# A change to a kernel

A Trainium2 kernel in raw Bass. Each change is traced through the code before it is run; then its result is given, and at the end why.

## The inputs

From the reference program:

~~~python
kernel_name = 'mk_adaln_attn_ffn_d4_seqx_r8_a2a9c1'
~~~

The reference program's inputs, by name, type and shape:

~~~text
x: float32 [4, 256, 256]
fside_BxSxS_0: float32 [4, 256, 256]
cond_512: float32 [4, 64]
L0_cond_w: float32 [256]
L0_cond_u: float32 [256]
L0_attn_w_qkv: float32 [256, 768]
L0_attn_b_qkv: float32 [768]
L0_attn_w_out: float32 [256, 256]
L0_attn_b_out: float32 [256]
L0_cond2_w: float32 [256]
L0_cond2_u: float32 [256]
L0_ffn_gate_w: float32 [16, 256]
L0_ffn_w13: float32 [16, 352, 256]
L0_ffn_w2: float32 [16, 256, 176]
L0_ffn_sw13: float32 [704, 256]
L0_ffn_sw2: float32 [256, 352]
L1_cond_w: float32 [256]
L1_cond_u: float32 [256]
L1_attn_key: float32 [2, 256, 256]
L1_attn_value: float32 [2, 256, 256]
L1_attn_Wqkv: float32 [768, 256]
L1_attn_Wproj: float32 [256, 256]
L1_attn_bproj: float32 [256]
L1_cond2_w: float32 [256]
L1_cond2_u: float32 [256]
L1_ffn_router_w: float32 [8, 256]
L1_ffn_gate_w: float32 [8, 176, 256]
L1_ffn_up_w: float32 [8, 176, 256]
L1_ffn_down_w: float32 [8, 256, 176]
L2_cond_w: float32 [256]
L2_cond_u: float32 [256]
L2_attn_A: float32 [256, 64]
L2_attn_B: float32 [256, 64]
L2_attn_C_w: float32 [256, 256]
L2_attn_C_b: float32 [256]
L2_attn_D_w: float32 [256, 256]
L2_attn_D_b: float32 [256]
L2_attn_log_delta: float32 [256]
L2_cond2_w: float32 [256]
L2_cond2_u: float32 [256]
L2_ffn_w_gate: float32 [1024, 256]
L2_ffn_w_up: float32 [1024, 256]
L2_ffn_w_down: float32 [256, 1024]
L2_ffn_ln_weight: float32 [1024]
L3_cond_w: float32 [256]
L3_cond_u: float32 [256]
L3_attn_Wq: float32 [256, 512]
L3_attn_Wk: float32 [256, 256]
L3_attn_Wv: float32 [256, 256]
L3_attn_Wo: float32 [512, 256]
L3_cond2_w: float32 [256]
L3_cond2_u: float32 [256]
L3_ffn_Wg: float32 [8, 256, 256]
L3_ffn_Wu: float32 [8, 256, 256]
L3_ffn_Wd: float32 [8, 256, 256]
L3_ffn_Ga: float32 [2, 256, 64]
L3_ffn_Gb: float32 [2, 64, 256]
L3_ffn_Ua: float32 [2, 256, 64]
L3_ffn_Ub: float32 [2, 64, 256]
L3_ffn_Da: float32 [2, 256, 64]
L3_ffn_Db: float32 [2, 64, 256]
L3_ffn_Wr: float32 [256, 8]
L3_ffn_temperature: float32 [1]
~~~

## The kernel

This version passes the check below. Parts that the changes do not touch are left out, as marked.

~~~python
from contextlib import ExitStack
import numpy as np
import concourse.bass as bass
from concourse import mybir
F32 = mybir.dt.float32
F32R = mybir.dt.float32r
BF16 = mybir.dt.bfloat16
ALU = mybir.AluOpType
ACT = mybir.ActivationFunctionType
AX = mybir.AxisListType
P = 128
B, T, C = 4, 256, 256
N = B * T
KC = C // P
HALF = N // 2
HEADS, SLOT = 16, 32
GROUPS = HEADS * SLOT // P
# ... lines 18 to 34 left out
def build(nc, io, out):
    ctx = ExitStack()
    with ctx:
# ... lines 38 to 41 left out
        banks = ctx.enter_context(nc.psum_tensor("bank", [P, 8, 512], F32))
        bank = [banks[:, i, :] for i in range(8)]
        x = sb("x", [P, KC, N])
        work = sb("work", [P, 4, N])
        h = work[:, 0:2, :]
# ... lines 47 to 53 left out
        cond_bc = work[:, 3, 0:B * 64].rearrange("p (b d) -> p b d", b=B)
# ... lines 55 to 64 left out
        ident_bf = sb("ident_bf", [P, P], BF16)
        negmask = sb("negmask", [P, 3 * P], BF16)
        starts = sb("starts", [P, 3 * 64])
        one_row = sb("one_row", [1, P])
        rope = work[:, 0, 0:2 * T].rearrange("p (i t) -> p i t", i=2)
# ... lines 70 to 80 left out
        v_sb = sb("v_sb", [P, 2, HEADS * SLOT])
# ... lines 82 to 92 left out
        act_m = work[:, 2, :].rearrange("p (h t) -> p h t", h=2)
        act_a = work[:, 3, :].rearrange("p (h t) -> p h t", h=2)
# ... lines 95 to 109 left out
        sum_cols = sb("sum_cols", [P, GROUPS, SLOT])
# ... lines 111 to 120 left out
        y_sb = v_sb[:, 0, 0:C]
# ... lines 122 to 142 left out
        slot_v = sem("slot_v")
# ... lines 144 to 269 left out
        misc_in = sem("misc_in")
# ... lines 271 to 275 left out
        def setup_sp(sp):
# ... lines 277 to 281 left out
            sp.dma_start(bias_attn[:, :], io["attn_bias"]).then_inc(misc_in, 16)
            sp.dma_start(rope, io["rope"][:, 0:2, :]).then_inc(misc_in, 16)
            sp.dma_start(bias_v[:, :], io["L0_bias_v"].unsqueeze(0).to_broadcast([P, C])).then_inc(misc_in, 16)
# ... lines 285 to 301 left out
        def lora_sp(sp, e):
            sp.dma_start(lora_sb, io["lora"][e]).then_inc(lora_in, 16)
            for f in range(2):
                sp.dma_start(w_raw[:, f, :], io["L3_w"][2 * e + f]).then_inc(lora_raw[f], 16)
        def lora_out_sp(sp, e):
            sp.wait_ge(lora_add, 10 * e + 10)
            for f in range(2):
                sp.dma_start(lora_dram[2 * e + f], w_raw[:, f, :]).then_inc(lora_out, 16)
            sp.wait_ge(lora_out, 32 * e + 32)
        def setup_pool(pool):
            pool.memset(ident[:, :], 0.0).then_inc(const_p, 1)
            pool.memset(ident_bf[:, :], 0.0).then_inc(const_p, 1)
            pool.memset(negmask[:, :], 0.0).then_inc(const_p, 1)
            pool.memset(sum_cols[:, :, :], 0.0).then_inc(const_p, 1)
            pool.memset(starts[:, :], 1.0).then_inc(const_p, 1)
            pool.memset(half_c[:, :], -0.5).then_inc(const_p, 1)
            pool.memset(magic_c[:, 0:1], MAGIC).then_inc(const_p, 1)
            pool.memset(magic_c[:, 1:2], -MAGIC).then_inc(const_p, 1)
            pool.memset(floor_c[:, 0:1], -1e-8).then_inc(const_p, 1)
            pool.memset(floor_c[:, 1:2], 1e-8).then_inc(const_p, 1)
            pool.memset(sum_rows[:, :, :], 0.0).then_inc(const_p, 1)
            pool.memset(sum_pick[:, :, :], 0.0).then_inc(const_p, 1)
            pool.memset(one_row[:, :], 1.0).then_inc(const_p, 1)
            pool.memset(wkv_d[:, :, T::T + 1], 0.0).then_inc(const_p, 1)
            pool.wait_ge(const_p, 14)
            pool.memset(starts[:, 0:128:16], 0.0).then_inc(const_p, 1)
            pool.memset(starts[:, 128:192:8], 0.0).then_inc(const_p, 1)
            for m in (ident, ident_bf):
                pool.affine_select(out=m[:, :], in_=m[:, :], compare_op=ALU.not_equal, fill=1.0, base=0,
                                   pattern=[[-1, P]], channel_multiplier=1).then_inc(const_p, 1)
            for at in (0, 2 * P):
                m = negmask[:, at:at + P]
                pool.affine_select(out=m, in_=m, compare_op=ALU.is_ge, fill=NEG, base=0,
                                   pattern=[[-1, P]], channel_multiplier=1).then_inc(const_p, 1)
            for g in range(GROUPS):
                pool.memset(sum_cols[:, g, g::GROUPS], 1.0).then_inc(const_p, 1)
                split = sum_rows[:, g, :].rearrange("p (j d) -> p j d", d=SLOT)
                pool.affine_select(out=split, in_=split, compare_op=ALU.not_equal, fill=1.0, base=-g,
                                   pattern=[[-SLOT, P // SLOT], [0, SLOT]], channel_multiplier=1).then_inc(const_p, 1)
                split = sum_pick[:, g, g::GROUPS].rearrange("p (j i) -> p j i", j=P // SLOT)
# ... lines 342 to 347 stand in the diff
                tok = slice(b * T, b * T + T)
                pool.wait_ge(setup_a, 7 + b)
                if b == 1:
                    pool.wait_ge(g_done, 1)
                pool.tensor_tensor(ekv[:, :, b, :], ek[:, :, b, :], side[:, :, tok], ALU.mult).then_inc(const_p, 1)
        def ternary_abs_act(act, i, half):
            if half == 0:
                act.wait_ge(wq_in, 16 * i + 16)
            act.activation(wq_flat[i][:, half * N:half * N + N], wq_raw[:, half * N:half * N + N], ACT.Abs,
                           accum_out=wq_stat[:, i, 2 + half:3 + half]).then_inc(wq_abs, 1)
        def ternary_scale_dve(dve, i):
            at = 7 * i
            dve.wait_ge(wq_back, 16 * i + 16)
            dve.tensor_reduce(wq_stat[:, i, 0:1], wq_rows, AX.X, ALU.add).then_inc(wq_step, 1)
            dve.wait_ge(wq_step, at + 1)
            dve.tensor_scalar(wq_stat[:, i, 1:2], wq_stat[:, i, 0:1], 1.0 / (C * L2I), 1e-5, ALU.mult, ALU.max).then_inc(wq_step, 1)
            dve.wait_ge(wq_step, at + 2)
            dve.reciprocal(wq_stat[:, i, 2:3], wq_stat[:, i, 1:2]).then_inc(wq_step, 1)
        def ternary_round_dve(dve, i, half):
            if half == 0:
                dve.wait_ge(wq_step, 7 * i + 3)
            w = wq_raw[:, half * N:half * N + N]
            dve.tensor_scalar(w, w, wq_stat[:, i, 2:3], MAGIC, ALU.mult, ALU.add).then_inc(wq_step, 1)
        def ternary_clip_dve(dve, i, half):
            dve.wait_ge(wq_step, 7 * i + 4 + half)
            w = wq_raw[:, half * N:half * N + N]
            dve.tensor_scalar(w, w, MAGIC + 1.0, MAGIC - 1.0, ALU.min, ALU.max).then_inc(wq_step, 1)
        def ternary_act(act, i, half):
            act.wait_ge(wq_step, 7 * i + 6 + half)
            a = act.activation(wq_flat[i][:, half * N:half * N + N], wq_raw[:, half * N:half * N + N], ACT.Identity,
                               bias=magic_c[:, 1:2])
            if half:
                a.then_inc(wq_done, 1)
        def setup_act(act):
            act.wait_ge(setup_v, 1)
            act.activation(ek[:, :, 0, :], ek[:, :, 0, :], ACT.Exp).then_inc(setup_a, 1)
            act.wait_ge(cond_in, 32)
            act.activation(ew[:, 0, :], wu[:, 0, :, :].rearrange("p c n -> p (c n)"), ACT.Exp).then_inc(setup_a, 1)
            act.wait_ge(setup_a, 2)
            act.activation(ew[:, 1, :], ew[:, 0, :], ACT.Exp, scale=-1.0).then_inc(setup_a, 1)
# ... lines 388 to 394 left out
            for half in range(2):
                tok = slice(half * HALF, half * HALF + HALF)
                act.activation(work[:, 2:4, tok], x[:, :, tok], ACT.Tanh, scale=0.5).then_inc(n_tanh, 1)
            act.preload_act_table_set("natural_log_exp_and_others")
            act.wait_ge(const_p, 10)
            inv_act(act, 0)
            act.wait_ge(setup_v, 10)
            act.activation(ekv[:, :, 0, :], ekv[:, :, 0, :], ACT.Identity, scale=gscale[:, 0, 0:1]).then_inc(setup_a, 1)
            act.wait_ge(wkv_ev, 1)
            values_act(act, 0)
            act.wait_ge(setup_v, 11)
            values_act(act, 1)
            act.activation(ek[:, :, 1:B, :], ek[:, :, 1:B, :], ACT.Exp).then_inc(setup_a, 1)
            values_act(act, 2)
            values_act(act, 3)
            decay_act(act, 1)
        def values_act(act, b):
            tok = slice(b * T, b * T + T)
            act.activation(side[:, :, tok], side[:, :, tok], ACT.Identity, scale=gscale[:, 0, b:b + 1]).then_inc(setup_a, 1)
        def setup_dve(dve):
            dve.wait_ge(side_in, 16)
            dve.tensor_scalar(ek[:, :, 0, :], side[:, :, 0:T], 30.0, None, ALU.min).then_inc(setup_v, 1)
            dve.wait_ge(cond_in, 32)
            dve.tensor_reduce(tf4[:, 0, :], cond_bc, AX.X, ALU.add).then_inc(setup_v, 1)
            dve.wait_ge(setup_a, 1)
            dve.tensor_tensor(ekv[:, :, 0, :], ek[:, :, 0, :], side[:, :, 0:T], ALU.mult).then_inc(setup_v, 1)
            dve.wait_ge(setup_a, 4)
            dve.tensor_scalar(tf4[:, 2, :], tf4[:, 1, :], 0.25, 0.75, ALU.mult, ALU.add).then_inc(setup_v, 1)
            dve.wait_ge(setup_v, 4)
            dve.tensor_tensor(decay[:, :, :].rearrange("p c (n b) -> p (c n) b", b=B),
                              ew[:, 1, :].unsqueeze(2).to_broadcast([P, KC * CONDS, B]),
                              tf4[:, 2, :].unsqueeze(1).to_broadcast([P, KC * CONDS, B]), ALU.mult).then_inc(setup_v, 1)
            dve.wait_ge(setup_v, 5)
            d, k = (t[:, :, :].rearrange("p c n -> p (c n)") for t in (decay, keep))
            dve.tensor_scalar(k, d, -1.0, 1.0, ALU.mult, ALU.add).then_inc(setup_v, 1)
            for ch in range(KC):
                scan_dve(dve, False, ch, 0)
                if ch == 0:
                    dve.wait_ge(setup_v, 6)
                    dve.scalar_tensor_tensor(out=k, in0=d, scalar=1.0, in1=k, op0=ALU.add, op1=ALU.mult).then_inc(setup_v, 1)
            for ch in range(KC):
                scan_dve(dve, True, ch, 0)
            dve.tensor_scalar(gscale[:, 0, :], tf4[:, 1, :], 0.05, 0.45, ALU.mult, ALU.add).then_inc(setup_v, 1)
            dve.tensor_scalar(gscale[:, 1, :], tf4[:, 1, :], -0.05, -0.45, ALU.mult, ALU.add).then_inc(setup_v, 1)
# ... lines 439 to 449 stand in the diff
            dve.wait_ge(side_rest, 16)
            dve.tensor_scalar(ek[:, :, 1:B, :], side[:, :, T:N].rearrange("p c (b t) -> p c b t", t=T), 30.0, None, ALU.min).then_inc(setup_v, 1)
        def lora_dve(dve, e, pieces=range(3)):
            if 0 in pieces:
                for f in range(2):
                    dve.wait_ge(lora_raw[f], 16 * (e + 1))
            for i in pieces:
                dve.wait_ge(lora_mm, 6 * e + 2 * i + 2)
                for n in (2 * i, 2 * i + 1):
                    if i < 2:
                        for f in range(2):
                            o = w_raw[:, f, n * P:n * P + P]
                            dve.tensor_tensor(o, lora_bank(e, n)[:, f * P:f * P + P], o, ALU.add).then_inc(lora_add, 1)
                    else:
                        o = w_raw[:, n - 4, 512:768]
                        dve.tensor_tensor(o, lora_bank(e, n), o, ALU.add).then_inc(lora_add, 1)
        def lora_pe(pe, e, pieces=range(3)):
            if 0 in pieces:
                pe.wait_ge(lora_in, 16 * (e + 1))
            for i in pieces:
                if e and i == 0:
                    pe.wait_ge(bit_q, 2)
                elif e:
                    pe.wait_ge(lora_add, 10 + 4 * i)
                for n in (2 * i, 2 * i + 1):
                    if i < 2:
                        a, b = (n // KC) * 2 * C, ((n // KC) * 2 + 1) * C
                        mm = pe.matmul(lora_bank(e, n), lora_at(a + n % KC * P, P), lora_at(b, C), start=True, stop=True)
                    else:
                        mm = pe.matmul(lora_bank(e, n), lora_at(4 * C + (n - 4) * P, P), lora_at(5 * C, C), start=True, stop=True)
                    mm.then_inc(lora_mm, 1)
        def lora_bank(e, n):
            return bank[7 if e else (1, 3, 2)[n // 2]][:, (n % 2) * C:(n % 2) * C + C]
        def lora_at(col, width):
            return lora_sb[:, col // 768, col % 768:col % 768 + width]
        attn_w = {l: sem(f"{l}_attn_w") for l in ("L0", "L0_out", "L1", "L3")}
        n_tanh = sem("n_tanh")
        n_gated = sem("n_gated")
        n_proj = sem("n_proj")
        n_copied = sem("n_copied")
# ... lines 490 to 501 left out
        n_ctx = sem("n_ctx")
# ... lines 503 to 508 left out
        class SoftmaxAttention:
# ... lines 510 to 512 left out
            def __init__(self, name, gate, units, x_ready, x_value, first, causal):
                self.name, self.gate, self.units = name, gate, units
                self.x_ready, self.x_value = x_ready, x_value
                self.first, self.causal = first, causal
# ... lines 517 to 522 left out
                self.tanh = work[:, 2:4, :] if causal else prob_mem[:, 0:2 * N].rearrange("p (k t) -> p k t", k=KC)
            def mixed(self, b):
                return attn_t if self.causal else work[:, b, :].rearrange("p (g t) -> p g t", t=T)
            def proj_pe(self, pe, b, n):
                f = self.first + b
# ... lines 528 to 543 left out
            def values_pe(self, pe, b):
                pe.wait_ge(n_added, 4 * (self.first + b) + 1)
# ... lines 546 to 550 left out
            def heads(self, p):
                return ((i, (2 * p + i) // 4, slice(SLOT * ((2 * p + i) % 4), SLOT * ((2 * p + i) % 4) + SLOT)) for i in range(2))
            def scores_pe(self, pe, b, p):
                f = self.first + b
# ... lines 555 to 558 left out
                if self.causal:
                    for i in range(2):
                        pe.matmul(bank[i][:, 0:384], ident_bf[:, :], negmask[:, :], start=True, stop=False)
# ... lines 562 to 566 left out
            def turn_pe(self, pe, b, g):
                f = self.first + b
                pe.wait_ge(n_maxed, 8 * f + 2 * g + 2)
                if g == 0:
                    pe.wait_ge(n_copied, 4 * f + 4)
                if g == 1:
                    pe.wait_ge(n_v_ready, f + 1)
                if g == 2 and b:
                    pe.wait_ge(n_normed, 2 * f - 1)
                if g == 3 and b:
                    if self.causal:
                        pe.wait_ge(n_x_done, f)
                    else:
                        pe.wait_ge(n_normed, 2 * f)
                if g >= 2 and b == 0:
                    pe.wait_ge(n_added, 4 * f + g)
                for q in range(2):
                    mm = pe.transpose(bank[7][:, q * P:q * P + P], self.maxes[:, g % 2, q, :], ident[:, :])
                mm.then_inc(n_turned, 1)
            def scores_t_pe(self, pe, b, g):
                i = 4 * (self.first + b) + g
                pe.wait_ge(n_added, i + 1)
                if i:
                    pe.wait_ge(n_exp, i)
                for k, q0, at in self.keys:
                    for j in range(4):
                        rows = slice(SLOT * j, SLOT * j + SLOT)
                        mm = pe.matmul(bank[2 + j][:, at:at + T - q0], qk[rows, GROUPS + g, k * P:k * P + P],
                                       qk[rows, g, q0:T], start=True, stop=True, tile_position=(SLOT * j, 0))
                mm.then_inc(n_scores_t, 1)
            def mix_pe(self, pe, b, g):
                f = self.first + b
                if self.causal:
                    pe.wait_ge(n_masked, 4 * f + g + 1)
                else:
                    pe.wait_ge(n_exp, 4 * f + g + 1)
                if g == 0:
                    pe.wait_ge(n_v_ready, f + 1)
                if g % 2 == 0 and 2 * f + g // 2:
                    pe.wait_ge(n_ctx, 2 * f + g // 2)
                p = self.p_t[g % 2]
                for k, q0, at in self.keys:
                    for j in range(4):
                        v0 = (4 * g + j) * SLOT
# ... lines 611 to 616 stand in the diff
                pe.wait_ge(n_added, 4 * f + 6 if b + 1 < B else 4 * f + 4)
                for g in range(GROUPS):
                    mm = pe.matmul(bank[7][:, 0:T], sum_pick[:, g, :], self.mixed(b)[:, g, :], start=(g == 0), stop=(g == GROUPS - 1))
                mm.then_inc(n_sums, 1)
            def spread_bank(self, b, half):
                return bank[6] if half and b + 1 == B else bank[7]
            def spread_pe(self, pe, b, half):
                f = self.first + b
                pe.wait_ge(n_inv, f + 1)
                if half and b + 1 < B:
                    pe.wait_ge(n_added, 4 * f + 7)
                for g in range(2):
                    mm = pe.matmul(self.spread_bank(b, half)[:, g * T:g * T + T], sum_rows[:, 2 * half + g, :], self.inv, start=True, stop=True)
                mm.then_inc(n_spread, 1)
            def out_at(self, b, m):
                return bank[7][:, m * T:m * T + T]
            def out_pe(self, pe, b):
                if b == 0:
                    pe.wait_ge(attn_w["L0_out"], 16)
                pe.wait_ge(n_normed, 2 * b + 2)
                for m in range(KC):
                    for ch in range(GROUPS):
                        mm = pe.matmul(self.out_at(b, m), w_out[:, ch, m * P:m * P + P], attn_t[:, ch, :],
                                       start=(ch == 0), stop=(ch == GROUPS - 1))
                mm.then_inc(n_out, 1)
            def tanh_act(self, act):
                if not self.causal:
                    for half in range(2):
                        act.wait_ge(self.x_ready, self.x_value + 2 * half)
                        tok = slice(half * HALF, half * HALF + HALF)
                        act.activation(self.tanh[:, :, tok], x[:, :, tok], ACT.Tanh, scale=0.5).then_inc(n_tanh, 1)
                    act.preload_act_table_set("natural_log_exp_and_others")
            def inputs(self, b):
                return hb if self.causal else G[:, G_SLOT[self.gate], :, b * T:b * T + T]
            def heads_act(self, act, b, n):
                if self.causal:
                    return
                f, pair = self.first + b, self.PAIRS[n]
                act.wait_ge(n_proj, 4 * f + n + 1)
                if n < 2 and b:
# ... lines 657 to 665 left out
            def exp_act(self, act, b, g):
                i = 4 * (self.first + b) + g
# ... lines 668 to 671 left out
            def ctx_act(self, act, b, half):
                f = self.first + b
# ... lines 674 to 676 left out
                act.activation(self.mixed(b)[:, 2 * half:2 * half + 2, :], bank[6].rearrange("p (g t) -> p g t", g=2), ACT.Copy)\
                   .then_inc(n_ctx, 1)
# ... lines 679 to 697 left out
            def gate_dve(self, dve, b):
                g = G[:, G_SLOT[self.gate], :, b * T:b * T + T]
                dve.wait_ge(n_tanh, self.first // 2 + b // 2 + 1)
                dve.wait_ge(g_done, UNITS.index((self.gate, b)) + 1)
                if self.causal and b:
                    dve.wait_ge(n_vproj, b)
                dve.scalar_tensor_tensor(out=hb[:, :, :] if self.causal else g, in0=self.tanh[:, :, b * T:b * T + T], scalar=1.0,
                                         in1=g, op0=ALU.add, op1=ALU.mult).then_inc(n_gated, 1)
            def values_dve(self, dve, b):
                f = self.first + b
                dve.wait_ge(n_vproj, f + 1)
                if f:
                    dve.wait_ge(n_mixed, 4 * f)
                dst = v_sb[:, :, :].rearrange("p t (h s) -> p t h s", s=SLOT)[:, :, :, 0:16]
                src = bank[7].rearrange("p (t h e) -> p t h e", t=2, e=16)
                if self.causal:
                    for tt in range(2):
                        v = dve.tensor_tensor(dst[:, tt], src[:, tt], bias_v[:, :].rearrange("p (h e) -> p h e", e=16), ALU.add)
                else:
                    for tt in range(2):
                        v = dve.tensor_copy(dst[:, tt], src[:, tt])
                v.then_inc(n_v_ready, 1)
            def rope_dve(self, dve, b, n):
                if not self.causal:
                    return
                pair = self.PAIRS[n]
                dve.wait_ge(n_proj, 4 * b + n + 1)
                if b:
                    dve.wait_ge(n_scores_t, 4 * b - 2 if n < 2 else 4 * b)
                src = (bank[0], bank[1], bank[7], bank[7])[n]
                for g in range(2):
                    r = dve.scalar_tensor_tensor(out=qk[:, 2 * pair + g, :], in0=src[:, g * T:g * T + T],
                                                 scalar=turn_bias[:, pair // 2, 2 * pair % 4 + g:2 * pair % 4 + g + 1],
                                                 in1=turn_tab[:, pair // 2, :], op0=ALU.add, op1=ALU.mult)
                r.then_inc(n_copied, 1)
            def turn_weights_pool(self, pool):
                pool.wait_ge(attn_w["L0"], 16)
                w = [w_attn[:, kc, 0:2 * GROUPS * P].rearrange("p (h s) -> p h s", s=SLOT) for kc in range(KC)]
                for kc in range(KC):
                    q, k = w[kc][:, 0:HEADS, :], w[kc][:, HEADS:2 * HEADS, :]
                    pool.tensor_copy(q[:, :, 17:21], q[:, :, 0:4]).then_inc(w_turned, 1)
                    pool.tensor_copy(k[:, :, 21:25], k[:, :, 0:4]).then_inc(w_turned, 1)
                    for at in (0, 2):
                        pool.tensor_copy(q[:, :, 21:29].rearrange("p h (a e) -> p h a e", e=4)[:, :, :, at:at + 2],
# ... lines 742 to 748 stand in the diff
                sin = ([zero] * 21 + dims + dims + [zero] * 3, [zero] * 17 + dims + [zero] * 4 + dims + [zero] * 3)
# ... lines 750 to 755 stand in the diff
                    dve.stream_shuffle(turn_bias[:, i, :], bias_attn[:, i * GROUPS:i * GROUPS + GROUPS], bias[i]).then_inc(n_tab, 1)
                for i in range(2):
                    dve.stream_shuffle(turn_tab[:, i, :], rope[:, 0, :], cos[i]).then_inc(n_tab, 1)
                dve.wait_ge(n_tab, 3)
                dve.stream_shuffle(turn_rows[:, 1:2], turn_rows[:, 0:1], rows[1]).then_inc(n_tab, 1)
# ... lines 761 to 766 stand in the diff
                                             in1=sines[:, i, :], op0=ALU.subtract, op1=ALU.add).then_inc(n_tab, 1)
            def max_dve(self, dve, b, p):
                f, g = self.first + b, p // 2
                dve.wait_ge(n_scores, 8 * f + p + 1)
                if 4 * f + g >= 2:
                    dve.wait_ge(n_turned, 4 * f + g - 1)
                j = 2 * p % 4
                to = self.maxes[:, g % 2, :, SLOT * j + 16:SLOT * j + 64:SLOT]
                if self.causal:
                    for q, at, keys in self.queries:
                        r = dve.tensor_reduce(to[:, q, :], banks[:, 0:2, at:at + keys], AX.X, ALU.max, negate=True)
                else:
                    r = dve.tensor_reduce(to.rearrange("p h i -> p i h"), banks[:, 0:2, :].rearrange("p i (h k) -> p i h k", h=2),
                                          AX.X, ALU.max, negate=True)
                r.then_inc(n_maxed, 1)
            def add_dve(self, dve, b, g):
                dve.wait_ge(n_turned, 4 * (self.first + b) + g + 1)
                q = qk[:, g, :]
                dve.tensor_tensor(q, bank[7][:, 0:T], q, ALU.add).then_inc(n_added, 1)
            def inv_dve(self, dve, b):
                dve.wait_ge(n_sums, self.first + b + 1)
                dve.reciprocal(self.inv, bank[7][:, 0:T]).then_inc(n_inv, 1)
            def norm_dve(self, dve, b, half):
                dve.wait_ge(n_spread, 2 * (self.first + b) + half + 1)
                m = self.mixed(b)[:, 2 * half:2 * half + 2, :]
                dve.tensor_tensor(m, self.spread_bank(b, half).rearrange("p (g t) -> p g t", g=2), m, ALU.mult).then_inc(n_normed, 1)
            def tail_dve(self, dve, b):
                dve.wait_ge(n_out, self.first + b + 1)
                for m in range(KC):
                    xs, at = x[:, m, b * T:b * T + T], self.BIAS[self.name] + m
                    r = dve.scalar_tensor_tensor(out=xs, in0=self.out_at(b, m), scalar=bias_attn[:, at:at + 1], in1=xs,
                                                 op0=ALU.add, op1=ALU.add)
                r.then_inc(n_x_done, 1)
            def mask_pool(self, pool, b, g):
                if not self.causal:
                    return
                pool.wait_ge(n_exp, 4 * b + g + 1)
                for at in (0, 2 * P):
                    p = self.p_t[g % 2][:, :, at:at + P]
                    m = pool.affine_select(out=p, in_=p, compare_op=ALU.is_ge, fill=0.0, base=0,
                                           pattern=[[0, 4], [1, P]], channel_multiplier=-1)
                m.then_inc(n_masked, 1)
            def pool(self, pool):
                if not self.causal:
                    pool.wait_ge(self.x_ready, self.x_value)
                    pool.memset(act_s[:, 0, :], 0.0).then_inc(n_zeroed, 1)
                for b in range(B):
                    if b:
                        self.mask_pool(pool, b - 1, 3)
                    self.mask_pool(pool, b, 0)
                    self.sum_pool(pool, b, 0)
                    self.mask_pool(pool, b, 1)
                    self.mask_pool(pool, b, 2)
                    self.sum_pool(pool, b, 1)
                    if not self.causal and b == B - 2:
                        for p in (0, 1):
                            F1.gu_pool(pool, p)
                            F1.d_pool(pool, p)
                self.mask_pool(pool, B - 1, 3)
            def sum_pool(self, pool, b, i):
                if i < len(self.units[b]):
                    sum_pool(pool, self.units[b][i])
        class CausalAttention(SoftmaxAttention):
# ... lines 830 to 835 stand in the diff
                self.proj_pe(pe, 0, 1)
                for b in range(B):
                    if b:
                        self.scores_t_pe(pe, b - 1, 3)
                        self.mix_pe(pe, b - 1, 2)
                    self.scores_pe(pe, b, 0)
                    self.proj_pe(pe, b, 2)
                    self.scores_pe(pe, b, 1)
                    self.proj_pe(pe, b, 3)
                    self.scores_pe(pe, b, 2)
                    if b:
                        self.mix_pe(pe, b - 1, 3)
                    self.turn_pe(pe, b, 0)
                    self.scores_pe(pe, b, 3)
                    self.values_pe(pe, b)
                    self.scores_pe(pe, b, 4)
                    self.turn_pe(pe, b, 1)
                    self.scores_t_pe(pe, b, 0)
                    if b:
                        self.sums_pe(pe, b - 1)
                    self.scores_pe(pe, b, 5)
                    if b:
                        self.spread_pe(pe, b - 1, 0)
                    self.scores_pe(pe, b, 6)
                    self.scores_t_pe(pe, b, 1)
                    self.turn_pe(pe, b, 2)
                    self.mix_pe(pe, b, 0)
                    if b:
                        self.spread_pe(pe, b - 1, 1)
                    self.scores_pe(pe, b, 7)
                    self.scores_t_pe(pe, b, 2)
                    if b:
                        self.out_pe(pe, b - 1)
                    self.mix_pe(pe, b, 1)
                    self.turn_pe(pe, b, 3)
                    if b + 1 < B:
                        self.proj_pe(pe, b + 1, 0)
                        self.proj_pe(pe, b + 1, 1)
                self.scores_t_pe(pe, B - 1, 3)
                self.mix_pe(pe, B - 1, 2)
                self.mix_pe(pe, B - 1, 3)
                self.sums_pe(pe, B - 1)
                F0.gate_pe(pe, 0, 0)
                self.spread_pe(pe, B - 1, 0)
                F0.up_pe(pe, 0, 0)
                self.spread_pe(pe, B - 1, 1)
                F0.logits_pe(pe, 0)
                self.out_pe(pe, B - 1)
            def act(self, act):
                act.wait_ge(misc_in, 16 * 3)
                self.tanh_act(act)
                for b in range(B):
                    self.units_exp_act(act, b, 0)
                    if b:
                        self.exp_act(act, b - 1, 3)
                    self.scale_act(act, b, 0, 0)
                    self.scale_act(act, b, 0, 1)
                    if b:
                        self.ctx_act(act, b - 1, 1)
                    self.exp_act(act, b, 0)
                    if b == B - 1:
                        gate_exps_act(act, 2, (0, 1))
                    if b == 0:
                        act.wait_ge(n_gated, self.first + 1)
                    self.inv_act(act, b, 0)
                    self.exp_act(act, b, 1)
                    if b == B - 1:
                        gate_exps_act(act, 2, (2, 3))
                    self.exp_act(act, b, 2)
                    if b == B - 1:
                        act.wait_ge(n_gated, B)
                        gate_exps_act(act, 3, (0, 1))
                    self.scale_act(act, b, 1, 0)
                    self.scale_act(act, b, 1, 1)
                    self.ctx_act(act, b, 0)
                    if b == B - 1:
                        gate_exps_act(act, 3, (2, 3))
                    self.units_exp_act(act, b, 1)
                    self.inv_act(act, b, 1)
                self.exp_act(act, B - 1, 3)
                F0.tanh_act(act, 0)
                self.ctx_act(act, B - 1, 1)
            def dve(self, dve):
# ... lines 919 to 926 stand in the diff
                for b in range(B):
                    self.max_dve(dve, b, 0)
                    self.rope_dve(dve, b, 2)
                    self.scan_dve(dve, b, 0, False, 0)
                    self.max_dve(dve, b, 1)
                    self.scan_dve(dve, b, 0, False, 1)
                    self.rope_dve(dve, b, 3)
                    self.max_dve(dve, b, 2)
                    self.add_dve(dve, b, 0)
                    self.scan_dve(dve, b, 0, True, 0)
                    self.max_dve(dve, b, 3)
                    self.scan_dve(dve, b, 0, True, 1)
                    self.values_dve(dve, b)
                    self.max_dve(dve, b, 4)
                    self.add_dve(dve, b, 1)
                    self.den_dve(dve, b, 0)
                    if b:
                        self.inv_dve(dve, b - 1)
                    self.max_dve(dve, b, 5)
                    if b:
                        self.norm_dve(dve, b - 1, 0)
                    self.made_dve(dve, b, 0)
                    self.max_dve(dve, b, 6)
                    self.add_dve(dve, b, 2)
                    self.scan_dve(dve, b, 1, False, 0)
                    if b:
                        self.norm_dve(dve, b - 1, 1)
                    self.scan_dve(dve, b, 1, False, 1)
                    self.max_dve(dve, b, 7)
                    if b + 1 < B:
                        self.gate_dve(dve, b + 1)
                    if b:
                        self.tail_dve(dve, b - 1)
                    self.scan_dve(dve, b, 1, True, 0)
                    self.add_dve(dve, b, 3)
                    self.scan_dve(dve, b, 1, True, 1)
                    self.den_dve(dve, b, 1)
                    if b + 1 < B:
                        self.rope_dve(dve, b + 1, 0)
                        self.rope_dve(dve, b + 1, 1)
                    self.made_dve(dve, b, 1)
# ... lines 968 to 975 left out
        class OpenAttention(SoftmaxAttention):
# ... lines 977 to 1030 left out
            def out_pe(self, pe, tb, sources):
                if sources[0] == 0 and tb == 0:
                    pe.wait_ge(n_maxed, 8 * (self.first + B))
                if sources[-1] == B - 1:
                    pe.wait_ge(n_normed, 2 * (self.first + B) - 1 + tb // 2)
                else:
                    pe.wait_ge(n_normed, 2 * (self.first + B) - 2)
                for m in range(KC):
                    for ch in sources:
                        mm = pe.matmul(self.out_at(tb, m), w_out[:, ch, m * P:m * P + P], work[:, ch, tb * T:tb * T + T],
# ... lines 1041 to 1043 left out
            def act(self, act):
# ... lines 1045 to 1047 left out
                for b in range(B):
# ... lines 1049 to 1057 left out
                    if b == 0:
                        act.wait_ge(n_gated, self.first + B)
# ... lines 1060 to 1078 left out
                act.wait_ge(n_proj, 4 * (self.first + B))
                act.wait_ge(n_vproj, self.first + B)
# ... lines 1081 to 1149 left out
        class CappedAttention:
            PAIRS = (0, 2, 1, 3)
            WIDE = 384
            def __init__(self, gate, made, x_ready, x_value):
# ... lines 1154 to 1157 left out
                self.mixed = (attn_t, work[:, 2, :].rearrange("p (g t) -> p g t", t=T))
            KEYS = ((0, 0, 0), (1, P, T))
            SUM_INV = work[:, 3, 0:T]
# ... lines 1161 to 1190 left out
            def scores_pe(self, pe, b, g):
# ... lines 1192 to 1196 left out
                for k, q0, at in self.KEYS:
                    for j in range(4):
                        rows = slice(SLOT * j, SLOT * j + SLOT)
                        mm = pe.matmul(bank[j][:, at:at + T - q0], m[rows, GROUPS + g // 2, k * P:k * P + P], m[rows, g, q0:T],
                                       start=True, stop=True, tile_position=(SLOT * j, 0))
                mm.then_inc(c_scores, 1)
            def mix_pe(self, pe, b, g):
# ... lines 1204 to 1212 left out
                for k, q0, at in self.KEYS:
                    for j in range(4):
                        rows, v0 = slice(SLOT * j, SLOT * j + SLOT), b % 2 * C + (4 * (g // 2) + j) * SLOT
                        pe.matmul(bank[6][rows, q0:T], v_sb[:, k, v0:v0 + SLOT], p[:, j, at:at + T - q0],
                                  start=(k == 0), stop=(k == 1), tile_position=(0, SLOT * j))
                for k, q0, at in self.KEYS:
                    for j in range(4):
                        rows = slice(SLOT * j, SLOT * j + SLOT)
                        mm = pe.matmul(bank[7][rows, q0:T], sum_cols[:, g, :], p[:, j, at:at + T - q0],
                                       start=(g == 0 and k == 0), stop=(g == 3 and k == 1), tile_position=(0, SLOT * j))
# ... lines 1223 to 1338 left out
            def values_dve(self, dve, b):
# ... lines 1340 to 1342 left out
                dve.tensor_copy(v_sb[:, :, b % 2 * C:b % 2 * C + C], bank[4].rearrange("p (t c) -> p t c", t=2)).then_inc(c_v_ready, 1)
            def rope_dve(self, dve, b, n):
# ... lines 1345 to 1350 left out
                else:
                    dve.wait_ge(misc_in, 16 * 4)
# ... lines 1353 to 1444 left out
        class Experts:
            PERIOD = 10
            def __init__(self, name, gate, order, plain, experts, rows, units, unit_from, x_ready, x_value, route_at, sources, before, k):
# ... lines 1448 to 1464 left out
                first = c_rows[:, 0, :].rearrange("p (k t) -> p k t", k=KC) if name == "L3" else h[:, :, 0:HALF]
                self.h = (first, h[:, :, HALF:N])
# ... lines 1467 to 1495 left out
            def sp(self, sp):
# ... lines 1497 to 1501 left out
                if self.name == "L0":
                    sp.wait_ge(n_copied, 4 * B)
                    sp.dma_start(turn_tab[:, :, :], io["rope"][:, 2:4, :]).then_inc(misc_in, 16)
# ... lines 1505 to 1660 left out
            def extra_act(self, act, p, half):
                unit, i, _ = self.at(p, half)
# ... lines 1663 to 1760 left out
            def sum_pool(self, pool, p, half):
                unit, i, _ = self.at(p, half)
# ... lines 1763 to 1899 left out
            def done(self, dve, ins):
# ... lines 1901 to 1913 left out
            def count_dve(self, dve, out, src):
                reset = starts[:, 0:128] if self.E == 16 else starts[:, 128:192]
                self.done(dve, dve.tensor_tensor_scan(route[:, out, 0:TILES * self.E], reset, route[:, src, 0:TILES * self.E],
                                                      0.0, ALU.mult, ALU.add))
            def route0_dve(self, dve):
                L, do, tb = self, lambda ins: self.done(dve, ins), self.tab
# ... lines 1920 to 1961 left out
            def route1_dve(self, dve):
                L, do, tb = self, lambda ins: self.done(dve, ins), self.tab
# ... lines 1964 to 1986 left out
            def route2_dve(self, dve):
                L, do, tb = self, lambda ins: self.done(dve, ins), self.tab
# ... lines 1989 to 2023 left out
        def mixer_pe(pe):
            pe.wait_ge(cd_w, 16)
            for half in range(2):
                tok = slice(half * HALF, half * HALF + HALF)
                pe.wait_ge(mixer_gated, half + 1)
                for m in range(KC):
                    for col, first in ((C, 4), (0, 0)):
                        if half == 0 and m and first == 0:
                            pe.wait_ge(lora_add, 10)
                        for kc in range(KC):
                            mm = pe.matmul(bank[first + 2 * m + half][:, :], w_attn[:, kc, col + m * P:col + m * P + P],
# ... lines 2035 to 2127 left out
        def bit_pe(pe):
# ... lines 2129 to 2135 left out
            def turn_q(half):
                pe.wait_ge(bit_q, half + 1)
                for kc in range(KC):
                    for i in range(4):
                        mm = pe.transpose(bank[4 + half][:, :].bitcast(BF16)[:, kc * HALF + i * P:kc * HALF + i * P + P],
                                          hq_bf[:, half * 4 + i, kc * P:kc * P + P], ident_bf[:, :])
# ... lines 2142 to 2146 left out
            def gate_up(t):
# ... lines 2148 to 2151 left out
                for n, w, done in ((0, wq_g, bit_gate), (1, wq_u, bit_up)):
                    for half in range(2):
# ... lines 2154 to 2156 left out
                        mm.then_inc(done, 1)
            def turn_q2(t):
                pe.wait_ge(bit_q2, t + 1)
                for ch in range(L2I // P):
                    mm = pe.transpose(bank[4][:, :].bitcast(BF16)[:, ch * P:ch * P + P], h2_bf[:, ch * P:ch * P + P], ident_bf[:, :])
# ... lines 2162 to 2366 left out
        A0 = CausalAttention("L0", 0, ((1, 2), (3, 4), (5, 6), (7,)), x_in, 16, 0, True)
# ... lines 2368 to 2378 left out
        def _(sp):
# ... lines 2380 to 2396 left out
            for g in range(6):
                at, odd = (g // 2 * C, g % 2) if g < 4 else (g * C - 2 * C, 0)
                for kc in range(KC):
                    sp.dma_start(w_attn[:, kc, g * P:g * P + P].rearrange("p (j e) -> p j e", e=SLOT),
                                 io["L3_w_attn"][:, kc, at:at + C].rearrange("p (j r e) -> p r j e", r=2, e=SLOT)[:, odd])\
                      .then_inc(attn_w["L3"], 16)
            sp.dma_start(w_attn[:, :, 4 * C:5 * C], io["L3_w_attn"][:, :, 4 * C:5 * C]).then_inc(attn_w["L3"], 16)
            for g in range(GROUPS):
                for j in range(4):
                    to, at = SLOT * j, SLOT * (2 * (j % 2) + g % 2)
                    sp.dma_start(w_out[to:to + SLOT, g, :], io["L3_w_out"][at:at + SLOT, g // 2 * 2 + j // 2, :])\
# ... lines 2408 to 2418 left out
        def _(act):
            setup_act(act)
            A0.act(act)
# ... lines 2422 to 2429 left out
        def _(dve):
            setup_dve(dve)
            A0.dve(dve)
# ... lines 2433 to 2442 left out
        def _(pe):
            A0.pe(pe)
# ... lines 2445 to 2453 left out
        def _(pool):
            setup_pool(pool)
            A0.pool(pool)
# ... lines 2457 to 2464 left out
def padded_heads(w):
    full = np.zeros((w.shape[0], HEADS, SLOT), w.dtype)
    full[:, :, :w.shape[2]] = w
    return full.reshape(w.shape[0], HEADS * SLOT)
# ... lines 2469 to 2480 left out
def rope_tables():
    tab = np.zeros((SLOT, 4, T), np.float32)
    tab[:, 0] = 1.0
    for first, dims in ((0, 4), (2, 32)):
# ... lines 2485 to 2487 left out
        tab[0:half, first], tab[half:dims, first] = np.cos(angle), np.cos(angle)
        tab[0:half, first + 1], tab[half:dims, first + 1] = -np.sin(angle), np.sin(angle)
    return np.tile(tab, (P // SLOT, 1, 1))
def kernel(**inputs):
# ... lines 2492 to 2499 left out
    gates = [f"L{l}_{c}" for l in range(4) for c in ("cond", "cond2")]
    wu = np.stack([np.stack([v[f"{g}_{k}"] for g in gates], -1) for k in "wu"])
# ... lines 2502 to 2553 left out
~~~

## The check

Each version is built for the chip and then run in the instruction-level simulator with its race detector on. The run must end, and the outputs must be finite and agree with the reference within bounds. A version can fail by a data race, a semaphore race, a deadlock, NaN or inf, wrong values, a read of memory that it has not written, or a refusal by the build. The simulator fills memory that was never written with NaN and refuses most reads of bytes that still belong to an earlier tile.

## Change 1, to the kernel above

~~~diff
--- before.py
+++ after.py
@@ -342,6 +342,8 @@
                 pool.affine_select(out=split, in_=split, compare_op=ALU.not_equal, fill=1.0, base=-16,
                                    pattern=[[-SLOT, P // SLOT], [0, SLOT // GROUPS]], channel_multiplier=1).then_inc(const_p, 1)
             pool.memset(act_s[:, 0, :], 0.0).then_inc(n_zeroed, 1)
+            pool.memset(v_sb[:, :, :].rearrange("p t (h s) -> p t h s", s=SLOT)[:, :, :, 17:SLOT], 0.0).then_inc(slot_v, 1)
+            pool.memset(v_sb[:, :, 16::SLOT], 1.0).then_inc(slot_v, 1)
             sum_pool(pool, 0)
             A0.turn_weights_pool(pool)
             for b in range(1, B):
@@ -439,11 +441,9 @@
             dve.wait_ge(setup_v, 8)
             dve.reciprocal(gscale[:, 2, :], gscale[:, 0, :]).then_inc(setup_v, 1)
             den_dve(dve, 0)
-            dve.memset(v_sb[:, :, :], 0.0).then_inc(slot_v, 1)
             dve.wait_ge(const_p, CONSTS)
-            dve.wait_ge(slot_v, 1)
-            dve.memset(v_sb[:, :, 16::SLOT], 1.0).then_inc(slot_v, 1)
             dve.tensor_reduce(slot_one[:, :], ident[:, 16::SLOT], AX.X, ALU.add).then_inc(slot_v, 1)
+            A0.shuffles_dve(dve)
             dve.wait_ge(setup_v, 9)
             quotient_dve(dve, 0)
         def keys_dve(dve):
@@ -611,6 +611,12 @@
                         mm = pe.matmul(bank[6][SLOT * j:SLOT * j + SLOT, g % 2 * T + q0:g % 2 * T + T], v_sb[:, k, v0:v0 + SLOT],
                                        p[:, j, at:at + T - q0], start=(k == 0), stop=(k == 1), tile_position=(0, SLOT * j))
                 mm.then_inc(n_mixed, 1)
+            def warm_pe(self, pe, b, late, n):
+                done = 2 * (self.first + b) + late
+                if done:
+                    pe.wait_ge(n_ctx, done)
+                for _ in range(n):
+                    pe.matmul(bank[6][:, 0:384], ident_bf[:, :], negmask[:, :], start=True, stop=True)
             def sums_pe(self, pe, b):
                 f = self.first + b
                 pe.wait_ge(n_ctx, 2 * f + 2)
@@ -742,7 +748,7 @@
                                          q[:, :, 2 - at:4 - at].unsqueeze(2).to_broadcast([P, HEADS, 2, 2])).then_inc(w_turned, 1)
                         pool.tensor_copy(k[:, :, 17:29].rearrange("p h (a e) -> p h a e", e=4)[:, :, 0:3:2, at:at + 2],
                                          k[:, :, 2 - at:4 - at].unsqueeze(2).to_broadcast([P, HEADS, 2, 2])).then_inc(w_turned, 1)
-            def tables_dve(self, dve):
+            def shuffles_dve(self, dve):
                 one, zero, dims, turned = 15, 31, [0, 1, 2, 3], [2, 3, 0, 1]
                 own = list(range(16))
                 cos = (own + [one] + dims + [one] * 11, own + [one] * 5 + dims + [one] * 7)
@@ -750,6 +756,7 @@
                 bias = (own + [zero] + dims + turned + turned + [zero] * 3, own + [zero] + turned + dims + turned + [zero] * 3)
                 rows = ([0] * 21 + [16] * 8 + [0] * 3, [0] * 17 + [21] * 4 + [0] * 4 + [21] * 4 + [0] * 3)
                 sines = work[:, 1, 0:2 * T].rearrange("p (i t) -> p i t", i=2)
+                dve.wait_ge(misc_in, 16 * 3)
                 dve.wait_ge(slot_v, 3)
                 dve.stream_shuffle(turn_rows[:, 0:1], slot_one[:, :], rows[0]).then_inc(n_tab, 1)
                 for i in range(2):
@@ -761,6 +768,8 @@
                 dve.tensor_scalar(turn_bias[:, 1, :], turn_bias[:, 1, :], slot_one[:, 0:1], None, ALU.add).then_inc(n_tab, 1)
                 for i in range(2):
                     dve.stream_shuffle(sines[:, i, :], rope[:, 1, :], sin[i]).then_inc(n_tab, 1)
+            def tables_dve(self, dve):
+                sines = work[:, 1, 0:2 * T].rearrange("p (i t) -> p i t", i=2)
                 dve.wait_ge(n_tab, 9)
                 for i in range(2):
                     dve.scalar_tensor_tensor(out=turn_tab[:, i, :], in0=turn_tab[:, i, :], scalar=turn_rows[:, i:i + 1],
@@ -830,6 +839,8 @@
             def pe(self, pe):
                 pe.wait_ge(attn_w[self.name], 16)
                 pe.wait_ge(const_p, CONSTS)
+                pe.wait_ge(n_tanh, 1)
+                self.warm_pe(pe, 0, 0, 20)
                 pe.wait_ge(w_turned, 12)
                 pe.wait_ge(n_zeroed, 1)
                 self.proj_pe(pe, 0, 0)
@@ -919,8 +930,8 @@
                 dve.wait_ge(misc_in, 16 * 3)
                 dve.wait_ge(n_zeroed, 1)
                 self.gate_dve(dve, 0)
+                self.tables_dve(dve)
                 keys_dve(dve)
-                self.tables_dve(dve)
                 dve.wait_ge(n_tab, 11)
                 self.rope_dve(dve, 0, 0)
                 self.rope_dve(dve, 0, 1)
~~~

### Trace

1. Hunks, in diff order.
 - `setup_pool`: adds two Pool memsets on `v_sb` (slot columns 17..31 to 0.0, column 16 to 1.0), each with `slot_v` +1.
 - `setup_dve`: removes the two DVE memsets of `v_sb`, their two increments and `wait_ge(slot_v, 1)`; adds `A0.shuffles_dve(dve)` before `quotient_dve(dve, 0)`.
 - `SoftmaxAttention`: adds `warm_pe`, which writes `bank[6][:, 0:384]` from `ident_bf` and `negmask` and may wait on `n_ctx`.
 - `tables_dve` is split: `shuffles_dve` ends with the `sines` shuffles and gains `wait_ge(misc_in, 16 * 3)`; `tables_dve` keeps `wait_ge(n_tab, 9)` and the two final combines.
 - `CausalAttention.pe`: adds `wait_ge(n_tanh, 1)` and `warm_pe(pe, 0, 0, 20)`.
 - `CausalAttention.dve`: `tables_dve` now precedes `keys_dve`.

2. New Pool memsets, legality. `v_sb` is `[P, 2, 512]`. The rearrange gives `[P, 2, 16, 32]` and the slice `[P, 2, 16, 15]`, partition plus three free dims. The second is `[P, 2, 16]` with step 32. Both lie in SBUF, and Pool already memsets `starts` and `sum_cols`, allocated by the same `sb(name, shape)` form with no dtype argument. The byte sets are disjoint (17..31 against 16), so the two need no order between the Q7 cores.

3. Does dropping the full zero leave columns 0..15 unwritten when read? The reader is `mix_pe`, taking `v_sb[:, k, v0:v0 + SLOT]`, all 32 columns of a head. The writer of 0..15 is `values_dve`: `dst` is `[P, 2, 16, 16]` and `for tt in range(2)` covers both halves and all 16 heads. `mix_pe` at g = 0 has `pe.wait_ge(n_v_ready, f + 1)`; for f = 0 this is 1, incremented by the last of the two `tensor_tensor` instructions. All 32 columns are therefore written before the first mix.

4. Who orders Pool's columns 16..31 before the PE read? Previously DVE wrote them. Now the chain is: Pool memsets raise `slot_v`; DVE passes `wait_ge(slot_v, 3)` in `shuffles_dve`; DVE later issues `values_dve`, whose completion raises `n_v_ready`; PE waits for that. Pool's increment sits on the memset, and the Trainium skill's GPSIMD page says completion for a write means that the data has landed in SBUF on all cores. The chain holds.

5. `slot_v` totals. Pool gives 2 and `dve.tensor_reduce(slot_one...)` gives 1, total 3. Could the wait for 3 be met by a different set? Only these three printed increments exist, and 3 needs all of them. The dropped wait for 1 served only the WAW between the two old DVE memsets. The removed intermediate values have no other printed waiter. `slot_one` itself, which the first shuffle reads, is covered by the same 3.

6. Can DVE stall on `slot_v`? Pool reaches the new memsets after `wait_ge(const_p, 14)`, met by its own 14 increments, and the selects. The lines around them show no wait on DVE; `sum_pool(pool, 0)` and `turn_weights_pool` come afterwards. DVE already waits for `const_p >= CONSTS`, so it gets 3 in time.

7. Can DVE stall on `misc_in >= 48`? The three increments are the SP DMAs of `attn_bias`, `rope` and `bias_v`, issued consecutively in `setup_sp`. The fourth `misc_in` DMA waits for `n_copied >= 4 * B`, far later, so 48 means all three landed. Lines 277 to 281 of `setup_sp` are left out; nothing printed makes SP wait for `quotient_dve`. The ACT side waits for the same 48 only in `A0.act`. No cycle appears.

8. `n_tab` by hand: turn_rows 0 gives 1; the bias loop 2, 3; the `turn_tab` loop 4, 5; `wait_ge(n_tab, 3)`; turn_rows 1 gives 6; `tensor_scalar` on `turn_bias` 7; the two `sines` shuffles 8, 9. `tables_dve` waits for 9, adds two and reaches 11, which `wait_ge(n_tab, 11)` needs. In-place `turn_bias` is read after 3, when both bias shuffles are complete. The VectorE page says that the DRAIN does not make a same-engine read-after-write safe; the waits for 3, 9 and 11 cover the printed dependences.

9. Names after the split. `shuffles_dve` defines `one`, `zero`, `dims`, `turned`, `cos`, `bias`, `rows`, `sin` and `sines`. `tables_dve` uses `sines`, which it redefines identically, and `turn_tab`, `turn_rows` from the enclosing build. `A0` is bound before the engine bodies at the end run, and `setup_pool` already calls `A0.turn_weights_pool`.

10. Are the early tables overwritten before use? `sines` is `work[:, 1, 0:512]`, `rope` is `work[:, 0, 0:512]`. The printed setup users of `work` are `cond_bc` in row 3 and the Tanh output `work[:, 2:4, tok]`; `gate_dve(0)` reads rows 2..3 and writes `hb`. None touches row 1. The bodies of `quotient_dve`, `inv_act` and `decay_act`, and the allocation of `turn_tab`, are left out; no printed line gives them row 1. Residual doubt only.

11. Swap of `tables_dve` and `keys_dve`. `keys_dve` waits for `side_rest` and writes `ek[:, :, 1:B, :]` with a `setup_v` increment. The combines touch neither `ek` nor `setup_v`, so the `setup_v` order is unchanged and `setup_act` still receives its 11. `tables_dve` waits only on earlier DVE work.

12. `wait_ge(n_tanh, 1)` on PE. The increment is ACT's Tanh in `setup_act`. The printed waits ahead of it are `setup_v` 1, `cond_in` and `setup_a`; those come from DVE, DMA and ACT. Lines 388 to 394 are left out. PE's first work is `A0.pe`, and the printed DVE instructions before `setup_v` 6 wait on no PE result. No cycle is shown.

13. `warm_pe(pe, 0, 0, 20)`: `done = 2 * (0 + 0) + 0 = 0`, so the `n_ctx` wait is skipped. Twenty matmuls write 384 fp32 columns, 1536 bytes, within one 2 KiB bank. `ident_bf` `[128,128]` and `negmask` `[128,384]` are bf16 and complete at `const_p >= CONSTS`; the same operand pair is already used in `scores_pe`.

14. Does bank 6 have another user then? The next printed PE writer is `mix_pe`, with `start=True` at k = 0, which discards the leftover values for each column range. At k = 1, q0 = 128 lands on columns that k = 0 wrote. The TensorE page states that matmuls start and complete in program order, and all use the full 128 rows, so the row-tile hazard does not arise. `ctx_act` reads bank 6 after the mixes. The first mix follows the warm matmuls on the queue, so `n_mixed` completions also cover them. No printed ACT or DVE access to bank 6 falls inside setup.

15. Weighing. No fault was found on the printed lines. The riskiest new access is Pool's write of `v_sb` columns 16..31, read by PE; it closes with `dve.wait_ge(slot_v, 3)` ahead of `values_dve` and `pe.wait_ge(n_v_ready, f + 1)`. What remains is an unseen alias of `work[:, 1]`, `turn_tab` or `v_sb` in setup, which would be a race or wrong values. The forecast is that the version passes.

Verdict before the run: it passes the check (chance of passing: 80 in 100).

### Result

The version passed the check.

## Why change 1 passed

A near version failed with a semaphore race:

~~~text
SemaphoreRace: DVE (I-2250) increments semaphore 118:slot_v from 2 to 3 and is not ordered after Pool (I-9855)'s wait for it >= 1, which can be met by Pool (I-9853) (incremented it to 1) and also by this update: on hardware the wait may pass after either.
~~~

From that version to this one:

~~~diff
--- before.py
+++ after.py
@@ -343,6 +343,5 @@
                                    pattern=[[-SLOT, P // SLOT], [0, SLOT // GROUPS]], channel_multiplier=1).then_inc(const_p, 1)
             pool.memset(act_s[:, 0, :], 0.0).then_inc(n_zeroed, 1)
-            pool.memset(v_sb[:, :, :], 0.0).then_inc(slot_v, 1)
-            pool.wait_ge(slot_v, 1)
+            pool.memset(v_sb[:, :, :].rearrange("p t (h s) -> p t h s", s=SLOT)[:, :, :, 17:SLOT], 0.0).then_inc(slot_v, 1)
             pool.memset(v_sb[:, :, 16::SLOT], 1.0).then_inc(slot_v, 1)
             sum_pool(pool, 0)
~~~

`slot_v` now has increments from two engines: two Pool memsets, and DVE's `dve.tensor_reduce(slot_one[:, :], ...)`. No wait on `slot_v` orders that reduce after Pool, so DVE's increment may arrive first, between or last. A wait for 1 or 2 that the reduce is not ordered after could therefore be met by different increments.

The near version had such a wait: Pool filled all of `v_sb`, then ran `pool.wait_ge(slot_v, 1)` before writing column 16. The message says that this wait can be met by Pool I-9853 and also by DVE I-2250. These are likely the full memset and the `tensor_reduce`, the only printed `slot_v` increment on DVE.

Here the zero fill covers only `17:SLOT` and the ones go to `16::SLOT`. The bytes are disjoint, so no wait between the memsets is needed. The only printed wait left is `dve.wait_ge(slot_v, 3)`, which needs all three increments in any order. The rule that decides the case comes from the message.

In the kernel before the change all three increments were on DVE, in one queue, and the `tensor_reduce` came after `dve.wait_ge(slot_v, 1)`.

Columns 0 to 15, no longer zeroed, are written by `values_dve` before `mix_pe` passes `pe.wait_ge(n_v_ready, f + 1)`.

The trace in hindsight. The forecast was right. Steps 2 and 5 decided it: the two Pool memsets touch disjoint columns, and the one wait for 3 "needs all of them". Steps 3 and 4 closed the unwritten columns and the Pool-to-PE order. Steps 7, 10, 12 and 14 rested partly on left-out lines: the start of `setup_sp`, the allocation of `turn_tab`, the ACT lines before the Tanh, and the causal `keys` behind "q0 = 128". The pass settles for the simulator the doubts about an alias of `work[:, 1]`, `turn_tab` or `v_sb`, and about a cycle through `n_tanh`. It settles nothing about the chip.

To carry over. When increments of one semaphore move to a second engine, list every wait on it and check whether an unordered increment from the other engine could meet a low value; splitting an overlapping fill into disjoint writes removes the need for such an intermediate wait.
